# A change to a kernel

A Trainium2 kernel in raw Bass. Each change is traced through the code before it is run; then its result is given, and at the end why.

## The inputs

From the reference program:

~~~python
kernel_name = 'mk_conv_preact_d2_conv_nchw8_r2_1a1ac5'
~~~

The reference program's inputs, by name, type and shape:

~~~text
x: float32 [2, 8, 256, 512]
L0_conv_Wq: float32 [8, 256, 256]
L0_conv_bq: float32 [8, 256]
L0_conv_q_conv_w: float32 [8, 8, 1, 7]
L0_conv_q_conv_b: float32 [8]
L0_conv_Wk: float32 [8, 256, 256]
L0_conv_bk: float32 [8, 256]
L0_conv_k_conv_w: float32 [8, 8, 1, 7]
L0_conv_k_conv_b: float32 [8]
L0_conv_Wv: float32 [8, 256, 256]
L0_conv_bv: float32 [8, 256]
L0_conv_v_conv_w: float32 [8, 8, 1, 7]
L0_conv_v_conv_b: float32 [8]
L0_conv_Wo: float32 [8, 256, 256]
L0_conv_bo: float32 [8, 256]
L0_conv_o_conv_w: float32 [8, 8, 1, 1]
L0_conv_o_conv_b: float32 [8]
L1_conv_weight: float32 [8, 8, 3, 3]
L1_conv_bias: float32 [8]
~~~

## The kernel

This version passes the check below. Parts that the changes do not touch are left out, as marked.

~~~python
import math
from contextlib import ExitStack
import numpy as np
import concourse.bass as bass
from concourse import mybir
FP32 = mybir.dt.float32
BF16 = mybir.dt.bfloat16
ALU = mybir.AluOpType
ACT = mybir.ActivationFunctionType
AX = mybir.AxisListType
B, C, F, W = 2, 8, 256, 512
P = 128
HEADS = 8
DH = F // HEADS
GROUPS = 4
CPG = C // GROUPS
FH = F // P
QKV = 3 * F
# ... lines 19 to 23 left out
WIN_UNROLL = 4
WPAD = WINDOWS * OW
YROWS = WPAD + 2 * PAD
KR = P // C
OR = KR - 3
# ... lines 29 to 53 left out
        used = [(h, at, k) for h in range(h0, h0 + n) for at, k in taps[h].items()]
        r0 = min(min(at[0] for _, at, _ in used), F - KR)
        assert max(at[0] for _, at, _ in used) < r0 + KR
# ... lines 57 to 71 left out
ENTRIES = SPHERE_SIDE.shape[1] // OR
CHUNK = 36
CHUNKS = -(-ENTRIES // CHUNK)
# ... lines 75 to 77 left out
    for i, (h0, n, r0, shifts, _) in enumerate(SPHERE_BLOCKS):
# ... lines 79 to 98 left out
def constants():
    cos, sin = rope_tables()
    part = np.arange(P)
# ... lines 102 to 111 left out
def allocators(nc, ctx):
    def sb(name, shape, dt=FP32):
        return ctx.enter_context(nc.sbuf_tensor(name, shape, dt))
    def ps(name, shape):
        return ctx.enter_context(nc.psum_tensor(name, shape, FP32))
# ... lines 117 to 125 stand in the diff
        GT = CPG * FH
        x = sb("p_x", [P, B * C * FH, W])
        xh = sb("p_xh", [P, B * C * FH, W], BF16)
        xl = sb("p_xl", [P, B * C * FH, W], BF16)
        stats = sb("p_stats", [P, B * GROUPS, GT * 6])
# ... lines 131 to 144 left out
        bias = [sb(f"p_bias{s}", [P, 2, QKV // 2]) for s in range(2)]
        WT = W // P
        y = [sb(f"p_y{s}", [P, 2, QKV // 2]) for s in range(WT)]
        acc = [ps(f"p_acc{s}", [P, 2, 512]) for s in range(WT)]
# ... lines 149 to 153 left out
        ones_set = sem("p_ones_set")
# ... lines 155 to 161 left out
        normed = sem("p_normed")
        x_hi = sem("p_x_hi")
        x_lo = sem("p_x_lo")
        acc_full = [sem(f"p_acc_full{s}") for s in range(2)]
        y_ready = [sem(f"p_y_ready{s}") for s in range(WT)]
        y_out = [sem(f"p_y_out{s}") for s in range(WT)]
        ORDER = [(b, g) for g in range(GROUPS) for b in range(B)]
# ... lines 169 to 175 stand in the diff
                             T["x"][b, g * CPG:(g + 1) * CPG].rearrange("c (f p) w -> p (c f) w", p=P)).then_inc(x_in[k], 16)
            sp.wait_ge(zero_set, 1)
# ... lines 178 to 193 left out
        def _(act):
# ... lines 195 to 204 left out
            def high_part(i, cc):
                act.wait_ge(w_in[cc], 16 * (i + 1))
                act.wait_ge(acc_full[cc], 1 + i * B * WT)
                nc.scalar.activation(wh[cc][:], w[cc][:], ACT.Copy).then_inc(wh_done, 1)
# ... lines 209 to 219 left out
        def _(pool):
            nc.gpsimd.memset(ones[:], 1.0 / P).then_inc(ones_set, 1)
            nc.gpsimd.memset(zero[:], 0.0).then_inc(zero_set, 1)
            with pool.Fori(0, C // 2) as i:
                for cc in range(2):
                    pool.wait_ge(wh_done, 2 * i + cc + 1)
# ... lines 226 to 232 stand in the diff
                for t in range(GT):
                    nc.vector.bn_stats(stats[:, b * GROUPS + g, 6 * t:6 * t + 6], x[:, t0 + t, :]).then_inc(tile_stats, 1)
# ... lines 235 to 259 left out
            with v.Fori(0, C // 2) as i:
                for cc in range(2):
                    v.wait_ge(bias_in[cc], 16 * (i + 1))
                    for b in range(B):
                        for t in range(WT):
                            n = (i * 2 + cc) * B + b
                            v.wait_ge(acc_full[cc], 1 + (i * B + b) * WT + t + 1)
                            v.wait_ge(y_out[t], 1 + 16 * n)
# ... lines 268 to 274 stand in the diff
            nc.tensor.matmul(acc[WT - 1][:, 0, B * GROUPS:2 * B * GROUPS], ones[:], mv[:, :, 1], start=True, stop=False).then_inc(stat_sums, 1)
            pe.wait_ge(group_stats, B * GROUPS + 2)
            nc.tensor.matmul(acc[WT - 1][:, 0, B * GROUPS:2 * B * GROUPS], ones[:], dev2[:], start=False, stop=True).then_inc(stat_sums, 1)
# ... lines 278 to 296 left out
def convolve(nc, T, Y, QK, V):
    with ExitStack() as ctx:
        sb, ps, sem = allocators(nc, ctx)
        KF = 2 * FH
# ... lines 301 to 308 left out
        turned = [sb(f"c_turned{s}", [P, KF, W]) for s in range(2)]
# ... lines 310 to 316 left out
        acc_full = [sem(f"c_acc_full{s}") for s in range(WIN_UNROLL)]
        qk_read = [sem(f"c_qk_read{s}") for s in range(WIN_UNROLL)]
        v_read = [sem(f"c_v_read{s}") for s in range(WIN_UNROLL)]
        v_stored = [sem(f"c_v_stored{s}") for s in range(WIN_UNROLL)]
# ... lines 321 to 330 left out
        block = ctx.enter_context(nc.Block())
        @block.sync
        def _(sp):
# ... lines 334 to 344 left out
            for b in range(B):
                with sp.Fori(0, WINDOWS // WIN_UNROLL) as i:
                    for s in range(WIN_UNROLL):
                        sp.wait_ge(acc_full[s], 1 + b * TURNS + i)
                        sp.dma_start(win[s][:], Y[b, bass.ds((i * WIN_UNROLL + s) * OW, KW)].rearrange("w c f -> (w c) f")
# ... lines 350 to 356 stand in the diff
                    for s in range(WIN_UNROLL):
                        pe.wait_ge(win_in[s], 16 * (b * TURNS + i + 1))
                        pe.wait_ge(qk_read[s], 1 + b * TURNS + i)
                        pe.wait_ge(v_read[s], 1 + b * TURNS + i)
                        for kf in range(KF):
                            nc.tensor.matmul(acc_qk[s][:, kf * C * OW:(kf + 1) * C * OW], win[s][:, kf * P:(kf + 1) * P],
                                             band[:, kf // FH, :], start=True, stop=True)
                        nc.tensor.matmul(acc_v[s][0:C * OW, 0:F], band[:, 2, :], win[s][:, 2 * F:3 * F],
# ... lines 365 to 371 stand in the diff
                    v.wait_ge(lo_done, b * C)
                with v.Fori(0, WINDOWS // WIN_UNROLL) as i:
# ... lines 374 to 396 left out
        def _(pool):
            for b in range(B):
                for o in range(C):
                    n = b * C + o
                    tab = [t[:].rearrange("p k (a w) -> p k a w", a=1).broadcast_to([P, 2, FH, W]) for t in (cos, sin)]
                    pool.wait_ge(turn_done, n + 1)
                    mine = qk[:, :, o, 0:W].rearrange("p (k f) w -> p k f w", k=2)
                    nc.gpsimd.tensor_tensor(mine, mine, tab[0], ALU.mult).then_inc(cos_done, 1)
                    other = turned[n % 2][:].rearrange("p (k f) w -> p k f w", k=2)
# ... lines 406 to 412 stand in the diff
                    for s in range(WIN_UNROLL):
                        act.wait_ge(acc_full[s], 1 + b * TURNS + i + 1)
                        act.wait_ge(v_stored[s], 1 + 16 * (b * TURNS + i))
# ... lines 416 to 433 left out
                act.wait_ge(lo_stored[s], 16 * B * C // 2)
def attend(nc, T, QK, V, Z):
# ... lines 436 to 624 stand in the diff
        NB = F // KR
        U = 4
        wmix = sb("r_wmix", [P, P])
        bmix = sb("r_bmix", [P, 1])
# ... lines 629 to 631 left out
        x1 = [sb(f"r_x1{s}", [P, W]) for s in range(U)]
        stats = sb("r_stats", [P, B, NB, 6])
# ... lines 634 to 636 left out
        acc = [ps(f"r_acc{s}", [P, W]) for s in range(U)]
        sums = ps("r_sums", [P, 2, B])
        consts_in = sem("r_consts_in")
# ... lines 640 to 648 stand in the diff
        dve = sem("r_dve")
        std_ready = sem("r_std_ready")
        s_stored = sem("r_s_stored")
# ... lines 652 to 657 stand in the diff
            for r in range(KR):
                sp.dma_start(wmix[r * C:(r + 1) * C, r * C:(r + 1) * C], T["w_mix"]).then_inc(consts_in, 16)
                sp.dma_start(bmix[r * C:(r + 1) * C], T["b_mix"]).then_inc(consts_in, 16)
            sp.dma_start(group[:], T["same_group"]).then_inc(consts_in, 16)
            for b in range(B):
# ... lines 663 to 671 stand in the diff
        def _(pool):
# ... lines 673 to 686 stand in the diff
            pe.wait_ge(dve, 3)
# ... lines 688 to 707 stand in the diff
            nc.vector.tensor_copy(small[:, 0, :], sums[:, 0, :]).then_inc(dve, 1)
            nc.vector.tensor_tensor(small[:, 1, :], mv[:, :, 0], sums[:, 0, :], ALU.subtract).then_inc(dve, 1)
# ... lines 710 to 714 left out
            nc.vector.reciprocal(out[:, :, 0], small[:, 5, :]).then_inc(dve, 1)
            v.wait_ge(dve, 5)
# ... lines 717 to 728 stand in the diff
            act.wait_ge(dve, 4)
            nc.scalar.activation(small[:, 5, :], small[:, 4, :], ACT.Sqrt).then_inc(std_ready, 1)
            act.wait_ge(dve, 6)
# ... lines 732 to 738 stand in the diff
        M = OR * C
        side = sb("s_side", [P, CHUNKS * CHUNK * OR])
        centre = sb("s_centre", [P, CHUNKS * CHUNK * OR])
# ... lines 742 to 746 left out
        mat_h = sb("s_mat_h", [P, CHUNKS * CHUNK, M], BF16)
        mat_l = sb("s_mat_l", [P, CHUNKS * CHUNK, M], BF16)
        bias = sb("s_bias", [M, 1])
        norm = sb("s_norm", [P, B, 2])
        raw = [sb(f"s_raw{s}", [P, XROW]) for s in range(B)]
        xn = [sb(f"s_xn{s}", [P, XROW]) for s in range(B)]
# ... lines 753 to 766 stand in the diff
        xh_done = [sem(f"s_xh_done{s}") for s in range(B)]
        xl_done = [sem(f"s_xl_done{s}") for s in range(B)]
# ... lines 769 to 774 stand in the diff
        block = ctx.enter_context(nc.Block())
        def blocks(engine):
            for first, count in SPHERE_RUNS:
# ... lines 778 to 787 left out
        def _(sp):
# ... lines 789 to 799 left out
            for at, h0, n, r0, shifts, e0 in blocks(sp):
                c0, cols = span(shifts)
# ... lines 802 to 809 left out
        def _(pool):
            for at, h0, n, r0, shifts, e0 in blocks(pool):
                for b in range(B):
                    pool.wait_ge(y_ready[b], at + 1)
                    pool.dma_start(out[b, :, bass.ds(h0, n)].rearrange("c h w -> h c w"),
                                   y[b][0:n * C]).then_inc(y_stored[b], 16)
            for b in range(B):
                pool.wait_ge(y_stored[b], 16 * BLOCKS)
        @block.scalar
        def _(act):
# ... lines 820 to 828 stand in the diff
                    act.wait_ge(raw_in[b], 16 * (at + 1))
                    act.wait_ge(xl_done[b], at)
                    nc.scalar.activation(xn[b][:, 0:cols], raw[b][:, 0:cols], ACT.Identity, bias=norm[:, b, 1:2],
                                         scale=norm[:, b, 0:1]).then_inc(xn_done[b], 1)
                    act.wait_ge(xn_done[b], at + 1)
                    act.wait_ge(acc_full[b], at)
# ... lines 835 to 841 stand in the diff
                    nc.vector.tensor_tensor(l_[0:k, o, :].rearrange("p (s c) -> p s c", c=C),
                                            w_[0:k, o, :].unsqueeze(1).broadcast_to([k, KR, C]),
# ... lines 844 to 853 stand in the diff
                    v.wait_ge(xh_done[b], at + 1)
                    nc.vector.tensor_tensor(xl[b][:, 0:cols], xn[b][:, 0:cols], xh[b][:, 0:cols], ALU.subtract).then_inc(xl_done[b], 1)
                for b in range(B):
# ... lines 857 to 859 left out
                    nc.vector.scalar_tensor_tensor(y[b][0:n * C], acc[b][0:n * C, :], bias[0:n * C], res[b][0:n * C],
                                                   ALU.add, ALU.add).then_inc(y_ready[b], 1)
        @block.tensor
        def _(pe):
# ... lines 864 to 876 stand in the diff
                    pe.wait_ge(y_ready[b], at)
                    for j, s in enumerate(shifts):
                        c0 = s - min(shifts)
# ... lines 880 to 883 left out
                        last = nc.tensor.matmul(acc[b][0:M, :], lo, xh[b][:, c0:c0 + W], start=False, stop=j == len(shifts) - 1)
                    last.then_inc(acc_full[b], 1)
def program(nc, T, out):
    def dram(name, shape, dt=FP32):
        return nc.dram_tensor(name, shape, dt).ap()
    Y = dram("Y", (B, YROWS, C, QKV))
    QK = dram("QK", (B, C, 2, 2, F, W), BF16)
    V = dram("V", (B, C, WPAD, F))
    Z = dram("Z", (B, F, C, W))
    X1 = dram("X1", (B, F, C, XROW))
    S = dram("S", (P, B, 2))
# ... lines 895 to 921 left out
    T, ins = {}, {}
# ... lines 923 to 925 left out
        T[name] = nc.dram_tensor("in_" + name, v.shape, mybir.dt.from_np(v.dtype), kind="ExternalInput").ap()
# ... lines 927 to 929 left out
~~~

## The check

Each version is built for the chip and then run in the instruction-level simulator with its race detector on. The run must end, and the outputs must be finite and agree with the reference within bounds. A version can fail by a data race, a semaphore race, a deadlock, NaN or inf, wrong values, a read of memory that it has not written, or a refusal by the build. The simulator fills memory that was never written with NaN and refuses most reads of bytes that still belong to an earlier tile.

## Change 1, to the kernel above

~~~diff
--- before.py
+++ after.py
@@ -117,9 +117,11 @@
     def sem(name):
         return ctx.enter_context(nc.semaphore(name))
     return sb, ps, sem
-def primed(engine, sems):
+def used(n):
+    return not isinstance(n, int) or n > 0
+def primed(engine, sems, n):
     for s in sems:
-        engine.sem_inc(s, 1)
+        engine.sem_inc(s, n)
 def project(nc, T, Y):
     with ExitStack() as ctx:
         sb, ps, sem = allocators(nc, ctx)
@@ -169,7 +171,7 @@
         block = ctx.enter_context(nc.Block())
         @block.sync
         def _(sp):
-            primed(sp, y_out)
+            primed(sp, y_out, 1)
             for k, (b, g) in enumerate(ORDER):
                 t0 = (b * C + g * CPG) * FH
                 sp.dma_start(x[:, t0:t0 + GT, :],
@@ -226,7 +228,7 @@
                     nc.gpsimd.tensor_tensor(wl[cc][:], w[cc][:], wh[cc][:], ALU.subtract).then_inc(w_split, 1)
         @block.vector
         def _(v):
-            primed(v, y_ready)
+            primed(v, y_ready, 1)
             for k, (b, g) in enumerate(ORDER):
                 t0 = (b * C + g * CPG) * FH
                 v.wait_ge(x_in[k], 16)
@@ -268,7 +270,7 @@
                             nc.vector.tensor_tensor(y[t][:], acc[t][:, :, 0:QKV // 2], bias[cc][:], ALU.add).then_inc(y_ready[t], 1)
         @block.tensor
         def _(pe):
-            primed(pe, acc_full)
+            primed(pe, acc_full, 1)
             pe.wait_ge(ones_set, 1)
             pe.wait_ge(group_stats, B * GROUPS)
             nc.tensor.matmul(acc[WT - 1][:, 0, 0:B * GROUPS], ones[:], mv[:, :, 0], start=True, stop=True)
@@ -350,7 +352,7 @@
                                      ).then_inc(win_in[s], 16)
         @block.tensor
         def _(pe):
-            primed(pe, acc_full)
+            primed(pe, acc_full, 1)
             pe.wait_ge(consts_in, 16 * NCONST)
             for b in range(B):
                 with pe.Fori(0, WINDOWS // WIN_UNROLL) as i:
@@ -365,7 +367,7 @@
                                          start=True, stop=True).then_inc(acc_full[s], 1)
         @block.vector
         def _(v):
-            primed(v, qk_read)
+            primed(v, qk_read, 1)
             v.wait_ge(consts_in, 16 * NCONST)
             for b in range(B):
                 if b:
@@ -406,7 +408,7 @@
                     nc.gpsimd.tensor_tensor(other, other, tab[1], ALU.mult).then_inc(sin_done, 1)
         @block.scalar
         def _(act):
-            primed(act, v_read + v_stored)
+            primed(act, v_read + v_stored, 1)
             act.wait_ge(consts_in, 16 * NCONST)
             for b in range(B):
                 with act.Fori(0, WINDOWS // WIN_UNROLL) as i:
@@ -436,189 +438,290 @@
     with ExitStack() as ctx:
         sb, ps, sem = allocators(nc, ctx)
         QT = W // P
-        PB = 4
-        HB = B * HEADS
-        STEPS = HB * QT
+        STEPS = HEADS * QT
+        CHANNELS = 2
+        UNITS = B * CHANNELS
+        ITERATIONS = C // CHANNELS
+        DV = DH + 1
+        KROWS = 3 * DH
+        SHIFTED = KROWS + 2
+        PROBS = 2
+        PARTS = 4
         ident = sb("a_ident", [P, P])
-        q = [sb(f"a_q{s}", [P, HEADS, W], BF16) for s in range(B)]
-        k = [sb(f"a_k{s}", [P, HEADS, W], BF16) for s in range(B)]
-        v = [sb(f"a_v{s}", [P, QT, F]) for s in range(B)]
-        wo = sb("a_wo", [P, FH, F])
-        bo = sb("a_bo", [P, FH])
-        negmax = sb("a_negmax", [P, 2 * QT])
-        total = sb("a_total", [P, 2 * QT])
-        inverse = sb("a_inverse", [P, 2 * QT])
-        prob = [sb(f"a_prob{s}", [P, W]) for s in range(PB)]
-        probT = [sb(f"a_probT{s}", [P, QT, W]) for s in range(2)]
-        o = [sb(f"a_o{s}", [P, QT, F]) for s in range(B)]
+        ident16 = sb("a_ident16", [P, P], BF16)
+        o = [sb(f"a_o{s}", [P, QT, F]) for s in range(2)]
+        q = [sb(f"a_q{u}", [SHIFTED, HEADS, W], BF16) for u in range(UNITS)]
+        k = [sb(f"a_k{u}", [SHIFTED, HEADS, W], BF16) for u in range(UNITS)]
+        v = [sb(f"a_v{s}", [P, QT, F]) for s in range(2)]
+        vp = [sb(f"a_vp{s}", [P, QT * HEADS, DV + DH], BF16) for s in range(2)]
+        wo = [sb(f"a_wo{s}", [P, FH, F]) for s in range(CHANNELS)]
+        bo = [sb(f"a_bo{s}", [P, FH]) for s in range(CHANNELS)]
+        negmax = [sb(f"a_negmax{u}", [P, STEPS]) for u in range(UNITS)]
+        maxparts = [sb(f"a_maxparts{u}", [P, 2 * HEADS, QT], BF16) for u in range(UNITS)]
+        maxrows = [sb(f"a_maxrows{u}", [2 * HEADS, W], BF16) for u in range(UNITS)]
+        prob = [sb(f"a_prob{s}", [P, QT, W]) for s in range(PROBS)]
+        ph = [sb(f"a_ph{s}", [P, QT, W], BF16) for s in range(PARTS)]
+        pl = [sb(f"a_pl{s}", [P, QT, W], BF16) for s in range(PARTS)]
+        inverse = [sb(f"a_inverse{s}", [P, QT]) for s in range(2)]
         oT = sb("a_oT", [P, FH, W])
         z = [sb(f"a_z{s}", [P, W]) for s in range(FH)]
-        score = [ps(f"a_score{s}", [P, W]) for s in range(PB)]
-        turn = [ps(f"a_turn{s}", [P, QT, P]) for s in range(2)]
-        mix = ps("a_mix", [P, 2, QT, DH])
+        row = [ps(f"a_row{s}", [P, W]) for s in range(2)]
+        col = [ps(f"a_col{s}", [P, W]) for s in range(2)]
+        mix = [ps(f"a_mix{s}", [P, QT, DV]) for s in range(2)]
+        turned = ps("a_turned", [2 * HEADS, W])
         out = ps("a_out", [P, W])
         const_in = sem("a_const_in")
-        qk_in = [sem(f"a_qk_in{s}") for s in range(B)]
-        v_in = [sem(f"a_v_in{s}") for s in range(B)]
-        wo_in = sem("a_wo_in")
-        score_full = sem("a_score_full")
+        ident16_set = sem("a_ident16_set")
+        ones_set = sem("a_ones_set")
+        qk_in = [sem(f"a_qk_in{u}") for u in range(UNITS)]
+        max_in = [sem(f"a_max_in{u}") for u in range(UNITS)]
+        v_in = [sem(f"a_v_in{s}") for s in range(2)]
+        wo_in = [sem(f"a_wo_in{s}") for s in range(CHANNELS)]
+        v_hi = sem("a_v_hi")
+        v_lo = sem("a_v_lo")
+        row_full = sem("a_row_full")
         max_done = sem("a_max_done")
+        max_hi = sem("a_max_hi")
+        max_split = sem("a_max_split")
+        max_turned = sem("a_max_turned")
+        max_kept = sem("a_max_kept")
+        col_full = sem("a_col_full")
         exp_done = sem("a_exp_done")
-        turned = sem("a_turned")
-        kept = [sem(f"a_kept{s}") for s in range(2)]
+        hi_act = sem("a_hi_act")
+        hi_dve = sem("a_hi_dve")
+        lo_dve = sem("a_lo_dve")
+        lo_pool = sem("a_lo_pool")
         mixed = sem("a_mixed")
         inverted = sem("a_inverted")
-        normed = [sem(f"a_normed{s}") for s in range(B)]
-        out_full = [sem(f"a_out_full{s}") for s in range(B)]
-        out_kept = [sem(f"a_out_kept{s}") for s in range(B)]
+        normed = sem("a_normed")
+        out_full = sem("a_out_full")
+        out_kept = sem("a_out_kept")
         z_stored = [sem(f"a_z_stored{s}") for s in range(FH)]
-        QK_LOADS = 8
-        TURN_LAG = 3
-        MIX_AT = {QT * (hh + 1) + 1: hh for hh in range(HB)}
-        TAIL_AT = {QT * HEADS * (s + 1) + 5 + 2 * j: (s, j) for s in range(B) for j in range(4)}
-        LAST = STEPS + TURN_LAG + 16
+        QK_LOADS = 6
+        HI_ACT, LO_DVE, LO_POOL = 3, 1, 3
+        SPLIT = STEPS
+        EXP = STEPS + 7
+        MIX = EXP + 2 * QT + 1
+        NORM = MIX + QT
+        TAIL = NORM + (HEADS - 1) * QT + 3
+        BODY = UNITS * STEPS
+        assert TAIL + 2 * 2 * FH + 2 < BODY
+        def pipeline(engine, ops):
+            at = [[f for p, f in ops if p == t] for t in range(2 * BODY)]
+            for t in range(BODY):
+                for f in at[t]:
+                    f(0)
+            with engine.Fori(0, ITERATIONS - 1) as i:
+                for t in range(BODY):
+                    for f in at[BODY + t]:
+                        f(i)
+                    for f in at[t]:
+                        f(i + 1)
+            for t in range(BODY, 2 * BODY):
+                for f in at[t]:
+                    f(ITERATIONS - 1)
+        def steps(first, emit, kinds=range(QT)):
+            return [(STEPS * u + first + t, lambda i, u=u, t=t: emit(i, u, t // QT, t % QT))
+                    for u in range(UNITS) for t in range(STEPS) if t % QT in kinds]
+        def heads(first, emit):
+            return [(STEPS * u + first + QT * h, lambda i, u=u, h=h: emit(i, u, h)) for u in range(UNITS) for h in range(HEADS)]
+        def units(first, emit):
+            return [(STEPS * u + first, lambda i, u=u: emit(i, u)) for u in range(UNITS)]
+        def tails(first, emit, kinds=range(2 * FH)):
+            return [(STEPS * u + first + 2 * j, lambda i, u=u, j=j: emit(i, u, j)) for u in range(UNITS) for j in kinds]
         block = ctx.enter_context(nc.Block())
         @block.sync
         def _(sp):
             sp.dma_start(ident[:], T["ident"]).then_inc(const_in, 16)
-            with sp.Fori(0, C) as i:
-                for s in range(B):
-                    sp.wait_ge(normed[s], 1 + i * HEADS)
-                    src = QK[s, bass.ds(i, 1)].rearrange("a p k f w -> (a p) k f w")
-                    for r in range(2):
-                        for part in range(2):
-                            row = (2 * r + part) * DH
-                            sp.dma_start(q[s][row:row + DH], src[part, 0].rearrange("(h d) w -> d h w", d=DH)).then_inc(qk_in[s], 16)
-                            row = (2 * part + r) * DH
-                            sp.dma_start(k[s][row:row + DH], src[part, 1].rearrange("(h d) w -> d h w", d=DH)).then_inc(qk_in[s], 16)
-                    sp.dma_start(v[s][:], V[s, bass.ds(i, 1), 0:W].rearrange("a (t p) f -> p (a t) f", p=P)).then_inc(v_in[s], 16)
-                    if s == 0:
-                        sp.wait_ge(out_kept[1], 1 + 4 * i)
-                        sp.dma_start(wo[:], T["w_o"][bass.ds(i, 1)].rearrange("a (h p) f -> p (a h) f", p=P)).then_inc(wo_in, 16)
-                        sp.dma_start(bo[:], T["b_o"][bass.ds(i, 1)].rearrange("a p h -> p (a h)")).then_inc(wo_in, 16)
+            def load(i):
+                for u in range(UNITS):
+                    s, c, unit = u % B, CHANNELS * i + u // B, UNITS * i + u
+                    if used(unit - UNITS + 1):
+                        sp.wait_ge(col_full, STEPS * (unit - UNITS + 1))
+                    src = QK[s, bass.ds(c, 1)].rearrange("a p k (h d) w -> p k (a d) h w", d=DH)
+                    for r, (qpart, kpart) in enumerate(((0, 0), (0, 1), (1, 0))):
+                        sp.dma_start(q[u][r * DH:(r + 1) * DH], src[qpart, 0]).then_inc(qk_in[u], 16)
+                        sp.dma_start(k[u][r * DH:(r + 1) * DH], src[kpart, 1]).then_inc(qk_in[u], 16)
+                    if used(unit - 1):
+                        sp.wait_ge(v_lo, unit - 1)
+                    sp.dma_start(v[u % 2][:], V[s, bass.ds(c, 1), 0:W].rearrange("a (t p) f -> p (a t) f", p=P)).then_inc(v_in[u % 2], 16)
+                    if s == B - 1:
+                        if used(unit - UNITS + 1):
+                            sp.wait_ge(out_kept, 2 * FH * (unit - UNITS + 1))
+                        sp.dma_start(wo[u // B][:], T["w_o"][bass.ds(c, 1)].rearrange("a (h p) f -> p (a h) f", p=P)).then_inc(wo_in[u // B], 16)
+                        sp.dma_start(bo[u // B][:], T["b_o"][bass.ds(c, 1)].rearrange("a p h -> p (a h)")).then_inc(wo_in[u // B], 16)
+            load(0)
+            with sp.Fori(1, ITERATIONS) as i:
+                load(i)
         @block.tensor
         def _(pe):
-            primed(pe, [mixed, turned])
             pe.wait_ge(const_in, 16)
-            def scores(i, t):
-                s, h, qt = t // (HEADS * QT), t // QT % HEADS, t % QT
-                if t % (HEADS * QT) == 0:
-                    pe.wait_ge(qk_in[s], 16 * QK_LOADS * (i + 1))
-                pe.wait_ge(exp_done, 1 + i * STEPS + max(t - PB + 1, 0))
-                nc.tensor.matmul(score[t % PB][:], q[s][:, h, qt * P:(qt + 1) * P], k[s][:, h, :],
-                                 start=True, stop=True).then_inc(score_full, 1)
-            def turn_probs(i, t):
-                pe.wait_ge(exp_done, 1 + i * STEPS + t + 1)
-                pe.wait_ge(kept[t % 2], 1 + i * (STEPS // 2) + t // 2)
+            pe.wait_ge(ident16_set, 1)
+            pe.wait_ge(ones_set, UNITS)
+            def row_scores(i, u, h, qt):
+                step = BODY * i + STEPS * u + QT * h + qt
+                if h == 0 and qt == 0:
+                    pe.wait_ge(qk_in[u], 16 * QK_LOADS * (i + 1))
+                if used(step - 1):
+                    pe.wait_ge(max_done, step - 1)
+                nc.tensor.matmul(row[qt % 2][:], q[u][0:KROWS, h, qt * P:(qt + 1) * P], k[u][0:KROWS, h, :],
+                                 start=True, stop=True).then_inc(row_full, 1)
+            def turn_max(i, u):
+                unit = UNITS * i + u
+                pe.wait_ge(max_split, unit + 1)
+                if used(unit):
+                    pe.wait_ge(max_kept, unit)
+                for qt in range(QT):
+                    last = nc.tensor.matmul(turned[:, qt * P:(qt + 1) * P], maxparts[u][:, :, qt], ident16[:], start=True, stop=True)
+                last.then_inc(max_turned, 1)
+            def col_scores(i, u, h, kt):
+                step = BODY * i + STEPS * u + QT * h + kt
+                if h == 0 and kt == 0:
+                    pe.wait_ge(max_in[u], 16 * (i + 1))
+                if used(step - 1):
+                    pe.wait_ge(exp_done, step - 1)
+                nc.tensor.matmul(col[kt % 2][:], k[u][:, h, kt * P:(kt + 1) * P], q[u][:, h, :],
+                                 start=True, stop=True).then_inc(col_full, 1)
+            def mix_step(i, u, h, qt):
+                head = HEADS * (UNITS * i + u) + h
+                if qt == 0:
+                    if h == 0:
+                        pe.wait_ge(v_lo, UNITS * i + u + 1)
+                    pe.wait_ge(lo_dve, LO_DVE * (head + 1))
+                    pe.wait_ge(lo_pool, LO_POOL * (head + 1))
+                    if used(head - 1):
+                        pe.wait_ge(normed, head - 1)
+                at = slice(qt * P, (qt + 1) * P)
                 for kt in range(QT):
-                    last = nc.tensor.transpose(turn[t % 2][:, kt, :], prob[t % PB][:, kt * P:(kt + 1) * P], ident[:])
-                last.then_inc(turned, 1)
-            def mix_head(i, hh):
-                s, h = hh // HEADS, hh % HEADS
-                if h == 0:
-                    pe.wait_ge(v_in[s], 16 * (i + 1))
-                for par in range(2):
-                    pe.wait_ge(kept[par], 1 + i * (STEPS // 2) + (hh + 1) * QT // 2)
-                if hh >= 2:
-                    pe.wait_ge(normed[(hh - 2) // HEADS], 1 + i * HEADS + (hh - 2) % HEADS + 1)
-                for qt in range(QT):
-                    for kt in range(QT):
-                        last = nc.tensor.matmul(mix[:, hh % 2, qt, :], probT[hh % 2][:, kt, qt * P:(qt + 1) * P],
-                                                v[s][:, kt, h * DH:(h + 1) * DH], start=kt == 0, stop=kt == QT - 1)
+                    vpart = vp[u % 2][:, kt * HEADS + h, :]
+                    nc.tensor.matmul(mix[h % 2][:, qt, :], ph[h % PARTS][:, kt, at], vpart[:, 0:DV], start=kt == 0, stop=False)
+                    nc.tensor.matmul(mix[h % 2][:, qt, 0:DH], ph[h % PARTS][:, kt, at], vpart[:, DV:], start=False, stop=False)
+                    last = nc.tensor.matmul(mix[h % 2][:, qt, :], pl[h % PARTS][:, kt, at], vpart[:, 0:DV],
+                                            start=False, stop=kt == QT - 1)
                 last.then_inc(mixed, 1)
-            def tail(i, s, j):
+            def tail(i, u, j):
+                unit = UNITS * i + u
                 if j == 0:
-                    pe.wait_ge(normed[s], 1 + (i + 1) * HEADS)
-                    pe.wait_ge(out_kept[1 - s], 1 + 4 * (i + s))
-                else:
-                    pe.wait_ge(out_kept[s], 1 + 4 * i + j)
+                    pe.wait_ge(normed, HEADS * (unit + 1))
+                if used(2 * FH * unit + j):
+                    pe.wait_ge(out_kept, 2 * FH * unit + j)
                 if j < FH:
                     for qt in range(QT):
-                        last = nc.tensor.transpose(out[:, qt * P:(qt + 1) * P], o[s][:, qt, j * P:(j + 1) * P], ident[:])
+                        last = nc.tensor.transpose(out[:, qt * P:(qt + 1) * P], o[u % 2][:, qt, j * P:(j + 1) * P], ident[:])
                 else:
                     fo = j - FH
-                    pe.wait_ge(wo_in, 32 * (i + 1))
+                    if fo == 0:
+                        pe.wait_ge(wo_in[u // B], 32 * (i + 1))
                     for fh in range(FH):
-                        last = nc.tensor.matmul(out[:], wo[:, fh, fo * P:(fo + 1) * P], oT[:, fh, :],
+                        last = nc.tensor.matmul(out[:], wo[u // B][:, fh, fo * P:(fo + 1) * P], oT[:, fh, :],
                                                 start=fh == 0, stop=fh == FH - 1)
-                last.then_inc(out_full[s], 1)
-            with pe.Fori(0, C) as i:
-                for t in range(LAST):
-                    if t < STEPS:
-                        scores(i, t)
-                    if 0 <= t - TURN_LAG < STEPS:
-                        turn_probs(i, t - TURN_LAG)
-                    if t - TURN_LAG in MIX_AT:
-                        mix_head(i, MIX_AT[t - TURN_LAG])
-                    if t - TURN_LAG in TAIL_AT:
-                        tail(i, *TAIL_AT[t - TURN_LAG])
-        def keep(engine, copy, i, t):
-            engine.wait_ge(turned, 1 + i * STEPS + t + 1)
-            hh, qt = t // QT, t % QT
-            if qt < 2:
-                engine.wait_ge(mixed, 1 + i * HB + max(hh - 1, 0))
-            copy(probT[hh % 2][:, :, qt * P:(qt + 1) * P], turn[t % 2][:]).then_inc(kept[t % 2], 1)
+                last.then_inc(out_full, 1)
+            pipeline(pe, steps(0, row_scores) + units(SPLIT + 1, turn_max) + steps(EXP, col_scores) + steps(MIX, mix_step)
+                     + tails(TAIL, tail))
         @block.vector
         def _(ve):
-            primed(ve, normed + kept[1:] + [inverted])
-            def norm_head(i, hh):
-                s, h, c0 = hh // HEADS, hh % HEADS, hh % 2 * QT
-                ve.wait_ge(exp_done, 1 + i * STEPS + (hh + 1) * QT)
-                nc.vector.reciprocal(inverse[:, c0:c0 + QT], total[:, c0:c0 + QT]).then_inc(inverted, 1)
-                ve.wait_ge(inverted, 1 + i * HB + hh + 1)
-                ve.wait_ge(mixed, 1 + i * HB + hh + 1)
-                if h == 0:
-                    ve.wait_ge(out_kept[s], 1 + 4 * i)
-                nc.vector.tensor_tensor(o[s][:, :, h * DH:(h + 1) * DH], mix[:, hh % 2],
-                                        inverse[:, c0:c0 + QT].unsqueeze(2).broadcast_to([P, QT, DH]),
-                                        ALU.mult).then_inc(normed[s], 1)
-            with ve.Fori(0, C) as i:
-                for t in range(LAST):
-                    if t < STEPS:
-                        ve.wait_ge(score_full, i * STEPS + t + 1)
-                        nc.vector.reduce_max(negmax[:, t % (2 * QT):t % (2 * QT) + 1], score[t % PB][:], AX.X,
-                                             negate=True).then_inc(max_done, 1)
-                    if 0 <= t - TURN_LAG < STEPS and (t - TURN_LAG) % 2:
-                        keep(ve, nc.vector.tensor_copy, i, t - TURN_LAG)
-                    if t - TURN_LAG - 1 in MIX_AT:
-                        norm_head(i, MIX_AT[t - TURN_LAG - 1])
+            ve.wait_ge(const_in, 16)
+            nc.vector.tensor_copy(ident16[:], ident[:]).then_inc(ident16_set, 1)
+            for u in range(UNITS):
+                nc.vector.memset(k[u][KROWS:SHIFTED], 1.0).then_inc(ones_set, 1)
+            for s in range(2):
+                nc.vector.memset(vp[s][:, :, DH:DV], 1.0).then_inc(ones_set, 1)
+            def row_max(i, u, h, qt):
+                step = BODY * i + STEPS * u + QT * h + qt
+                ve.wait_ge(row_full, step + 1)
+                nc.vector.reduce_max(negmax[u][:, QT * h + qt:QT * h + qt + 1], row[qt % 2][:], AX.X, negate=True).then_inc(max_done, 1)
+            def split_max(i, u):
+                unit = UNITS * i + u
+                high, low = (maxparts[u][:, n * HEADS:(n + 1) * HEADS, :].rearrange("p h t -> p (h t)") for n in range(2))
+                ve.wait_ge(max_done, STEPS * (unit + 1))
+                nc.vector.tensor_copy(high, negmax[u][:]).then_inc(max_hi, 1)
+                ve.wait_ge(max_hi, unit + 1)
+                nc.vector.tensor_tensor(low, negmax[u][:], high, ALU.subtract).then_inc(max_split, 1)
+            def high_part(i, u, h, kt):
+                head = HEADS * (UNITS * i + u) + h
+                ve.wait_ge(exp_done, QT * head + kt + 1)
+                nc.vector.tensor_copy(ph[h % PARTS][:, kt, :], prob[h % PROBS][:, kt, :]).then_inc(hi_dve, 1)
+            def low_part(i, u, h, kt):
+                head = HEADS * (UNITS * i + u) + h
+                ve.wait_ge(hi_act, HI_ACT * head + kt + 1)
+                nc.vector.tensor_tensor(pl[h % PARTS][:, kt, :], prob[h % PROBS][:, kt, :], ph[h % PARTS][:, kt, :],
+                                        ALU.subtract).then_inc(lo_dve, 1)
+            def invert(i, u, h):
+                ve.wait_ge(mixed, QT * (HEADS * (UNITS * i + u) + h + 1))
+                nc.vector.reciprocal(inverse[h % 2][:].unsqueeze(2), mix[h % 2][:, :, DH:DV]).then_inc(inverted, 1)
+            def norm(i, u, h):
+                unit, head = UNITS * i + u, HEADS * (UNITS * i + u) + h
+                if h == 0 and used(unit - 1):
+                    ve.wait_ge(out_full, 2 * FH * (unit - 2) + FH)
+                ve.wait_ge(inverted, head + 1)
+                nc.vector.tensor_tensor(o[u % 2][:, :, h * DH:(h + 1) * DH], mix[h % 2][:, :, 0:DH],
+                                        inverse[h % 2][:].unsqueeze(2).broadcast_to([P, QT, DH]), ALU.mult).then_inc(normed, 1)
+            pipeline(ve, steps(0, row_max) + units(SPLIT, split_max) + steps(EXP + 1, high_part, kinds=(3,))
+                     + steps(EXP + 2, low_part, kinds=(0,)) + heads(NORM, invert) + heads(NORM + 1, norm))
         @block.scalar
         def _(act):
-            primed(act, out_kept + z_stored + kept[:1] + [exp_done])
-            def keep_out(i, s, j):
-                act.wait_ge(out_full[s], 4 * i + j + 1)
+            act.wait_ge(ones_set, UNITS + 2)
+            def v_high(i, u):
+                unit = UNITS * i + u
+                act.wait_ge(v_in[u % 2], 16 * (UNITS // 2 * i + u // 2 + 1))
+                if used(unit - 1):
+                    act.wait_ge(mixed, STEPS * (unit - 1))
+                nc.scalar.activation(vp[u % 2][:, :, 0:DH], v[u % 2][:].rearrange("p t (h d) -> p (t h) d", d=DH), ACT.Copy).then_inc(v_hi, 1)
+            def keep_max(i, u):
+                unit = UNITS * i + u
+                act.wait_ge(max_turned, unit + 1)
+                nc.scalar.activation(maxrows[u][:], turned[:], ACT.Copy).then_inc(max_kept, 1)
+            def load_max(i, u):
+                act.wait_ge(max_kept, UNITS * i + u + 1)
+                act.dma_start(q[u][KROWS:SHIFTED], maxrows[u][:]).then_inc(max_in[u], 16)
+            def exp(i, u, h, kt):
+                head = HEADS * (UNITS * i + u) + h
+                if kt == 0:
+                    if used(head - PROBS + 1):
+                        act.wait_ge(lo_dve, LO_DVE * (head - PROBS + 1))
+                        act.wait_ge(lo_pool, LO_POOL * (head - PROBS + 1))
+                    if used(head - PARTS + 1):
+                        act.wait_ge(mixed, QT * (head - PARTS + 1))
+                act.wait_ge(col_full, QT * head + kt + 1)
+                nc.scalar.activation(prob[h % PROBS][:, kt, :], col[kt % 2][:], ACT.Exp).then_inc(exp_done, 1)
+            def high_part(i, u, h, kt):
+                head = HEADS * (UNITS * i + u) + h
+                act.wait_ge(exp_done, QT * head + kt + 1)
+                nc.scalar.activation(ph[h % PARTS][:, kt, :], prob[h % PROBS][:, kt, :], ACT.Copy).then_inc(hi_act, 1)
+            def keep_out(i, u, j):
+                unit = UNITS * i + u
+                act.wait_ge(out_full, 2 * FH * unit + j + 1)
                 if j < FH:
-                    nc.scalar.activation(oT[:, j, :], out[:], ACT.Copy).then_inc(out_kept[s], 1)
+                    nc.scalar.activation(oT[:, j, :], out[:], ACT.Copy).then_inc(out_kept, 1)
                 else:
-                    if j == FH:
-                        act.wait_ge(wo_in, 32 * (i + 1))
-                    act.wait_ge(z_stored[j - FH], 1 + 16 * (2 * i + s))
-                    nc.scalar.activation(z[j - FH][:], out[:], ACT.Identity, bias=bo[:, j - FH:j - FH + 1]).then_inc(out_kept[s], 1)
-            def store_z(i, s, j):
-                if j >= FH:
-                    fo = j - FH
-                    act.wait_ge(out_kept[s], 1 + 4 * i + j + 1)
-                    act.dma_start(Z[s, fo * P:(fo + 1) * P, bass.ds(i, 1)].rearrange("f a w -> f (a w)"),
-                                  z[fo][:]).then_inc(z_stored[fo], 16)
-            with act.Fori(0, C) as i:
-                for t in range(LAST):
-                    if t < STEPS:
-                        hh = t // QT
-                        act.wait_ge(max_done, i * STEPS + t + 1)
-                        act.wait_ge(turned, 1 + i * STEPS + max(t - PB + 1, 0))
-                        if t % QT == 0:
-                            act.wait_ge(inverted, 1 + i * HB + max(hh - 1, 0))
-                        nc.scalar.activation(prob[t % PB][:], score[t % PB][:], ACT.Exp,
-                                             bias=negmax[:, t % (2 * QT):t % (2 * QT) + 1],
-                                             accum_out=total[:, t % (2 * QT):t % (2 * QT) + 1]).then_inc(exp_done, 1)
-                    if 0 <= t - TURN_LAG < STEPS and (t - TURN_LAG) % 2 == 0:
-                        keep(act, lambda to, frm: nc.scalar.activation(to, frm, ACT.Copy), i, t - TURN_LAG)
-                    if t - TURN_LAG - 1 in TAIL_AT:
-                        keep_out(i, *TAIL_AT[t - TURN_LAG - 1])
-                    if t - TURN_LAG - 2 in TAIL_AT:
-                        store_z(i, *TAIL_AT[t - TURN_LAG - 2])
+                    if used(unit):
+                        act.wait_ge(z_stored[j - FH], 16 * unit)
+                    nc.scalar.activation(z[j - FH][:], out[:], ACT.Identity, bias=bo[u // B][:, j - FH:j - FH + 1]).then_inc(out_kept, 1)
+            def store_z(i, u, j):
+                unit, fo = UNITS * i + u, j - FH
+                act.wait_ge(out_kept, 2 * FH * unit + j + 1)
+                act.dma_start(Z[u % B, fo * P:(fo + 1) * P, bass.ds(CHANNELS * i + u // B, 1)].rearrange("f a w -> f (a w)"),
+                              z[fo][:]).then_inc(z_stored[fo], 16)
+            pipeline(act, units(SPLIT + 2, keep_max) + units(SPLIT + 3, load_max) + units(EXP - 2, v_high) + steps(EXP, exp)
+                     + steps(EXP + 1, high_part, kinds=(0, 1, 2))
+                     + tails(TAIL + 1, keep_out) + tails(TAIL + 2, store_z, kinds=range(FH, 2 * FH)))
             for fo in range(FH):
-                act.wait_ge(z_stored[fo], 1 + 16 * B * C)
+                act.wait_ge(z_stored[fo], 16 * B * C)
+        @block.gpsimd
+        def _(pool):
+            def v_low(i, u):
+                pool.wait_ge(v_hi, UNITS * i + u + 1)
+                nc.gpsimd.tensor_tensor(vp[u % 2][:, :, DV:], v[u % 2][:].rearrange("p t (h d) -> p (t h) d", d=DH),
+                                        vp[u % 2][:, :, 0:DH], ALU.subtract).then_inc(v_lo, 1)
+            def low_part(i, u, h, kt):
+                head = HEADS * (UNITS * i + u) + h
+                if kt < HI_ACT:
+                    pool.wait_ge(hi_act, HI_ACT * head + kt + 1)
+                else:
+                    pool.wait_ge(hi_dve, head + 1)
+                nc.gpsimd.tensor_tensor(pl[h % PARTS][:, kt, :], prob[h % PROBS][:, kt, :], ph[h % PARTS][:, kt, :],
+                                        ALU.subtract).then_inc(lo_pool, 1)
+            pipeline(pool, units(EXP - 1, v_low) + steps(EXP + 2, low_part, kinds=(1, 2, 3)))
 def residual(nc, T, Z, X1, S):
     with ExitStack() as ctx:
         sb, ps, sem = allocators(nc, ctx)
@@ -640,9 +743,9 @@
         wzero = sem("r_wzero")
         z_in = [sem(f"r_z_in{s}") for s in range(U)]
         x_in = [sem(f"r_x_in{s}") for s in range(U)]
-        acc_full = [sem(f"r_acc_full{s}") for s in range(U)]
-        x1_ready = [sem(f"r_x1_ready{s}") for s in range(U)]
-        stats_done = [sem(f"r_stats_done{s}") for s in range(U)]
+        acc_full = sem("r_acc_full")
+        x1_ready = sem("r_x1_ready")
+        stats_done = sem("r_stats_done")
         x1_stored = [sem(f"r_x1_stored{s}") for s in range(U)]
         aggregated = sem("r_aggregated")
         summed = sem("r_summed")
@@ -652,6 +755,8 @@
         NCONST = 2 * KR + 1
         STORES = 3
         block = ctx.enter_context(nc.Block())
+        def before(b, i, s):
+            return b * NB + i * U + s
         @block.sync
         def _(sp):
             sp.wait_ge(wzero, 1)
@@ -663,9 +768,9 @@
                 with sp.Fori(0, NB // U) as i:
                     for s in range(U):
                         rows = bass.ds((i * U + s) * KR, KR)
-                        sp.wait_ge(acc_full[s], 1 + b * (NB // U) + i)
+                        sp.wait_ge(acc_full, U + before(b, i, s) - U + 1)
                         sp.dma_start(z[s][:], Z[b, rows].rearrange("h c w -> (h c) w")).then_inc(z_in[s], 16)
-                        sp.wait_ge(x1_ready[s], 1 + b * (NB // U) + i)
+                        sp.wait_ge(x1_ready, U + before(b, i, s) - U + 1)
                         sp.dma_start(x[s][:],
                                      T["x"][b, :, rows].rearrange("c h w -> h c w")).then_inc(x_in[s], 16)
         @block.gpsimd
@@ -673,14 +778,14 @@
             nc.gpsimd.memset(wmix[:], 0.0).then_inc(wzero, 1)
         @block.tensor
         def _(pe):
-            primed(pe, acc_full)
+            primed(pe, [acc_full], U)
             pe.wait_ge(consts_in, 16 * NCONST)
             for b in range(B):
                 with pe.Fori(0, NB // U) as i:
                     for s in range(U):
                         pe.wait_ge(z_in[s], 16 * (b * (NB // U) + i + 1))
-                        pe.wait_ge(x1_ready[s], 1 + b * (NB // U) + i)
-                        nc.tensor.matmul(acc[s][:], wmix[:], z[s][:], start=True, stop=True).then_inc(acc_full[s], 1)
+                        pe.wait_ge(x1_ready, U + before(b, i, s) - U + 1)
+                        nc.tensor.matmul(acc[s][:], wmix[:], z[s][:], start=True, stop=True).then_inc(acc_full, 1)
             pe.wait_ge(aggregated, B)
             nc.tensor.matmul(sums[:, 0, :], group[:], mv[:, :, 0], start=True, stop=True)
             nc.tensor.matmul(sums[:, 1, :], group[:], mv[:, :, 1], start=True, stop=False).then_inc(summed, 1)
@@ -688,20 +793,19 @@
             nc.tensor.matmul(sums[:, 1, :], group[:], small[:, 2, :], start=False, stop=True).then_inc(summed, 1)
         @block.vector
         def _(v):
-            primed(v, x1_ready)
+            primed(v, [x1_ready], U)
             v.wait_ge(consts_in, 16 * NCONST)
             for b in range(B):
                 with v.Fori(0, NB // U) as i:
                     for s in range(U):
                         turn = b * (NB // U) + i
-                        v.wait_ge(acc_full[s], 1 + turn + 1)
+                        v.wait_ge(acc_full, U + before(b, i, s) + 1)
                         v.wait_ge(x_in[s], 16 * (turn + 1))
-                        v.wait_ge(x1_stored[s], 1 + 16 * STORES * turn)
-                        nc.vector.scalar_tensor_tensor(x1[s][:], acc[s][:], bmix[:], x[s][:], ALU.add, ALU.add).then_inc(x1_ready[s], 1)
-                        v.wait_ge(x1_ready[s], 1 + turn + 1)
-                        nc.vector.bn_stats(stats[:, b, bass.ds(i * U + s, 1), :].rearrange("p a n -> p (a n)"), x1[s][:]).then_inc(stats_done[s], 1)
-            for s in range(U):
-                v.wait_ge(stats_done[s], B * NB // U)
+                        v.wait_ge(x1_stored[s], U + 16 * STORES * turn)
+                        nc.vector.scalar_tensor_tensor(x1[s][:], acc[s][:], bmix[:], x[s][:], ALU.add, ALU.add).then_inc(x1_ready, 1)
+                        v.wait_ge(x1_ready, U + before(b, i, s) + 1)
+                        nc.vector.bn_stats(stats[:, b, bass.ds(i * U + s, 1), :].rearrange("p a n -> p (a n)"), x1[s][:]).then_inc(stats_done, 1)
+            v.wait_ge(stats_done, B * NB)
             for b in range(B):
                 nc.vector.bn_aggr(mv[:, b, :], stats[:, b].rearrange("p n s -> p (n s)")).then_inc(aggregated, 1)
             v.wait_ge(summed, 1)
@@ -717,12 +821,12 @@
             nc.vector.scalar_tensor_tensor(out[:, :, 1], small[:, 0, :], -1.0, out[:, :, 0], ALU.mult, ALU.mult).then_inc(dve, 1)
         @block.scalar
         def _(act):
-            primed(act, x1_stored)
+            primed(act, x1_stored, U)
             for b in range(B):
                 with act.Fori(0, NB // U) as i:
                     for s in range(U):
                         rows = bass.ds((i * U + s) * KR, KR)
-                        act.wait_ge(x1_ready[s], 1 + b * (NB // U) + i + 1)
+                        act.wait_ge(x1_ready, U + before(b, i, s) + 1)
                         for to, frm, n in ((PAD_L, 0, W), (0, W - PAD_L, PAD_L), (PAD_L + W, 0, PAD_R)):
                             act.dma_start(X1[b, rows, :, to:to + n].rearrange("h c w -> (h c) w"),
                                           x1[s][:, frm:frm + n]).then_inc(x1_stored[s], 16)
@@ -732,7 +836,7 @@
             act.dma_start(S, out[:]).then_inc(s_stored, 16)
             act.wait_ge(s_stored, 16)
             for s in range(U):
-                act.wait_ge(x1_stored[s], 1 + 16 * STORES * B * NB // U)
+                act.wait_ge(x1_stored[s], U + 16 * STORES * B * NB // U)
 def sphere(nc, T, X1, S, out):
     with ExitStack() as ctx:
         sb, ps, sem = allocators(nc, ctx)
@@ -753,14 +857,14 @@
         xh = [sb(f"s_xh{s}", [P, XROW], BF16) for s in range(B)]
         xl = [sb(f"s_xl{s}", [P, XROW], BF16) for s in range(B)]
         res = [sb(f"s_res{s}", [M, W]) for s in range(B)]
-        y = [sb(f"s_y{s}", [M, W]) for s in range(B)]
+        y = [sb(f"s_y{s}", [P, W]) for s in range(B)]
         made = [ps(f"s_made{s}", [P, CHUNK * OR]) for s in range(4)]
         acc = [ps(f"s_acc{s}", [P, W]) for s in range(B)]
         consts_in = sem("s_consts_in")
         l_ready = sem("s_l_ready")
-        made_full = [sem(f"s_made_full{s}") for s in range(4)]
-        mat_hi = [sem(f"s_mat_hi{s}") for s in range(4)]
-        mat_lo = [sem(f"s_mat_lo{s}") for s in range(4)]
+        made_full = sem("s_made_full")
+        mat_hi = sem("s_mat_hi")
+        mat_lo = sem("s_mat_lo")
         raw_in = [sem(f"s_raw_in{s}") for s in range(B)]
         res_in = [sem(f"s_res_in{s}") for s in range(B)]
         xn_done = [sem(f"s_xn_done{s}") for s in range(B)]
@@ -769,6 +873,7 @@
         acc_full = [sem(f"s_acc_full{s}") for s in range(B)]
         y_ready = [sem(f"s_y_ready{s}") for s in range(B)]
         y_stored = [sem(f"s_y_stored{s}") for s in range(B)]
+        MADE = 4
         KS = 2 * 3 * KR
         KC = 3 * KR
         NCONST = 3 + 9 + OR + 1
@@ -820,9 +925,9 @@
             act.wait_ge(consts_in, 16 * NCONST)
             with act.Fori(0, CHUNKS) as i:
                 for o in range(C):
-                    act.wait_ge(made_full[o % 4], i * (C // 4) + o // 4 + 1)
+                    act.wait_ge(made_full, i * C + o + 1)
                     nc.scalar.activation(mat_h[:, bass.ds(i * CHUNK, CHUNK), o::C].rearrange("p e h -> p (e h)"),
-                                         made[o % 4][:], ACT.Copy).then_inc(mat_hi[o % 4], 1)
+                                         made[o % 4][:], ACT.Copy).then_inc(mat_hi, 1)
             for at, h0, n, r0, shifts, e0 in blocks(act):
                 c0, cols = span(shifts)
                 for b in range(B):
@@ -835,7 +940,7 @@
                     nc.scalar.activation(xh[b][:, 0:cols], xn[b][:, 0:cols], ACT.Copy).then_inc(xh_done[b], 1)
         @block.vector
         def _(v):
-            primed(v, mat_lo)
+            primed(v, [mat_lo], MADE)
             v.wait_ge(consts_in, 16 * NCONST)
             for o in range(C):
                 for k, w_, l_ in ((KS, w_side, l_side), (KC, w_centre, l_centre)):
@@ -844,10 +949,10 @@
                                             slot[0:k].unsqueeze(2).broadcast_to([k, KR, C]), ALU.mult).then_inc(l_ready, 1)
             with v.Fori(0, CHUNKS) as i:
                 for o in range(C):
-                    v.wait_ge(mat_hi[o % 4], i * (C // 4) + o // 4 + 1)
+                    v.wait_ge(mat_hi, i * C + o + 1)
                     at = bass.ds(i * CHUNK, CHUNK)
                     nc.vector.tensor_tensor(mat_l[:, at, o::C].rearrange("p e h -> p (e h)"), made[o % 4][:],
-                                            mat_h[:, at, o::C].rearrange("p e h -> p (e h)"), ALU.subtract).then_inc(mat_lo[o % 4], 1)
+                                            mat_h[:, at, o::C].rearrange("p e h -> p (e h)"), ALU.subtract).then_inc(mat_lo, 1)
             for at, h0, n, r0, shifts, e0 in blocks(v):
                 c0, cols = span(shifts)
                 for b in range(B):
@@ -864,13 +969,12 @@
             pe.wait_ge(l_ready, 2 * C)
             with pe.Fori(0, CHUNKS) as i:
                 for o in range(C):
-                    pe.wait_ge(mat_lo[o % 4], 1 + i * (C // 4) + o // 4)
+                    pe.wait_ge(mat_lo, MADE + i * C + o - MADE + 1)
                     cols = bass.ds(i * (CHUNK * OR), CHUNK * OR)
                     nc.tensor.matmul(made[o % 4][:], l_side[0:KS, o, :], side[0:KS, cols], start=True, stop=False)
                     nc.tensor.matmul(made[o % 4][:], l_centre[0:KC, o, :], centre[0:KC, cols],
-                                     start=False, stop=True).then_inc(made_full[o % 4], 1)
-            for s in range(4):
-                pe.wait_ge(mat_lo[s], 1 + CHUNKS * C // 4)
+                                     start=False, stop=True).then_inc(made_full, 1)
+            pe.wait_ge(mat_lo, MADE + CHUNKS * C)
             for at, h0, n, r0, shifts, e0 in blocks(pe):
                 for b in range(B):
                     pe.wait_ge(xl_done[b], at + 1)
~~~

### Trace

1. Inventory.
 - `primed` gains a count; `used(n)` is new. The project and convolve calls pass 1.
 - `attend` is rewritten: 4 units (2 batches × 2 channels) per iteration, 4 iterations, a `pipeline` helper. PSUM: `row`×2, `col`×2, `mix`×2, `turned`, `out`. GpSimd now works. New SBUF: `vp`, `maxparts`, `maxrows`, `ph`, `pl`, `ident16`.
 - `residual`: `acc_full`, `x1_ready` and `stats_done` become single semaphores, primed by U=4 where primed; `x1_stored` is primed by 4.
 - `sphere`: `made_full`, `mat_hi` and `mat_lo` become single; `mat_lo` is primed by 4; `y` is [P, W].

2. Space. PSUM needs 2+2+2+1+1 = 8 banks if each tensor takes a bank. Do the 528-byte `mix` tensors share one? In `sphere`, `made` is 36·13·4 = 1872 bytes, four in a row and each a one-bank matmul target, which works only if tensors start on banks. So `mix[0]` and `mix[1]` lie apart and 8 banks fit. SBUF per partition: q and k 64 KiB, prob/ph/pl 48 KiB, o and v 16 KiB, vp 8.1 KiB, wo, maxrows, oT and z 4 KiB each, small tensors about 2 KiB. The sum is near 154 KiB, far below 208 KiB.

3. Shapes and sums. Rows 0..95 hold q parts (0,0,1) against k parts (0,1,0): hi·hi, hi·lo, lo·hi. The lo·lo product is dropped, about 2^-18 relative. Rows 96 and 97 of q get the high and low negated max, and k there is 1.0 by `memset(k[u][KROWS:SHIFTED], 1.0)`. `maxrows` row n·8+h flows into `q[96+n, h, :]`; [16,512] and [2,8,512] hold equal counts in equal order. The store of `y[b][0:n*C]` into an h c w view has the same kind of shape mismatch. `maxparts[u][:, :, qt]` is [128,16], so `turned[:, qt*P:...]` is [16,128] with queries as columns. An error in the split max cancels, since column DH of `mix` sums the same probabilities.

4. Slot positions: STEPS=32, SPLIT=32, EXP=39, MIX=48, NORM=52, TAIL=83, BODY=128. The assert gives 93 < 128. The last position is 96+83+2+6=187 < 256, so no operation is lost. Each step kind occupies every slot once, and the counts rise in emission order.

5. Can `used` skip a needed wait, or produce a bad threshold? Units 0..3 at i=0 in the prologue are ints. Inside `Fori`, stage BODY+t holds only late operations of units 2 and 3: for unit 2, `norm` waits `out_full` ≥ 4·0+2 = 2, which is unit 0's two transposes of `o[0]`. For i+1, unit ≥ 4, so `STEPS*(unit-3)` ≥ 32. The last trip uses ints from i=3. No negative threshold appears.

6. q and k reload. Unit 4 waits `col_full` ≥ 32, all columns of unit 0; `row_scores` of unit 0 are earlier on the PE. Does `load_max` overwrite rows 96..97 too soon? It follows `max_kept`, then `max_turned`, `max_split`, the new rows, `qk_in` and that same `col_full` wait. The same chain orders reuse of `maxparts`, `negmax` and `maxrows`; the old DMA from `maxrows` is covered because PE waited on `max_in[u]` before `col_full`. Six DMAs give 96 per trip, and the PE waits for the full `16 * QK_LOADS * (i + 1)`, so no partial completion is taken as whole.

7. v and vp. Unit 2 reloads `v[0]` after `v_lo` ≥ 1. `v_high` of unit 2 waits `mixed` ≥ 32, unit 0's 32 mix steps. `v_low` follows `v_hi`. Who writes the ones column before PE reads it? DVE memsets 5 and 6; ACT waits `ones_set` ≥ 6, then `v_hi`, `v_lo`, PE. PE's own `ones_set` ≥ 4 covers only the k memsets, which come first on the FIFO Vector queue.

8. Probabilities. Head 2 rewrites `prob[0]` after `lo_dve` ≥ 1 and `lo_pool` ≥ 3. ACT's and DVE's high reads of head 0 lie behind these: pool kt=3 waits `hi_dve` ≥ 1, kt=2 waits `hi_act` ≥ 3. Head 4 rewrites `ph[0]` after `mixed` ≥ 4, and DVE and Pool inherit this through `exp_done` and `hi_act`. PE's two low waits cover every `ph` and `pl` slice. For head 31 the thresholds are `lo_dve` 32 and `lo_pool` 96, consistent.

9. Mix groups. For each qt the first write covers 33 columns with start, then adds to 0:32, then to 33. The Trainium skill's PSUM page says a start clears bits over the whole bank; the four qt groups run one after another, so a finished group loses only bits, not data. Bank `mix[h%2]` is rewritten after `normed` ≥ head-1, so head-2 was read. DVE reads start only at `mixed` ≥ 4(head+1), when this bank's writes are complete. `row`, `col` and `turned` have waits at step-1, step-1 and unit, which free the right bank.

10. Tail. `out` rewrites wait `out_kept` ≥ 4·unit+j. `oT` is rewritten after the next unit's `out_full`, behind the earlier PE reads. `wo[0]` is reloaded in unit 5 after `out_kept` ≥ 8, both users done. `bo` reaches ACT through PE's `wo_in` wait and `out_full`. `z_stored` ≥ 16·unit, final 16·16 = 256, equals 16 units.

11. Deadlock? `mix_step` at 48+4h needs Pool at 44+4h and norm at 45+4h. Exp at 39+4h needs mix at 35+4h. PE turn at 33 needs DVE at 32; ACT at 34 needs PE at 33. SP: unit 5 q/k needs slot 102 and, behind unit 4's v wait, unit 2's `v_lo` at 102, for use at 160. Unit 5's v waits slot 134, its wo slot 122; unit 6's v waits 166, and unit 7's q/k follow it for use at 224. Every wait points to an earlier slot, or to a producer in the same slot (row, column, and the copy behind `max_hi`) that waits only on earlier ones. No cycle.

12. Residual. With n = b·16+4i+s, `U + before - U + 1` = n+1. At n=0..3 the prime of 4 suffices; n=4 needs 5, so matmul 0 is complete; n=31 needs 32, so 28 operations are complete, up to index 27. Each merged semaphore is incremented by one engine in order. `stats_done` 32 = B·NB. `x1_stored` waits 4+48·turn, matching its prime.

13. Sphere. `mat_lo` at n=4 needs 5, so slot 0 is freed. The final 4+CHUNKS·8 includes all. `made_full` and `mat_hi` use i·8+o+1; o%4 equals n%4. `y` rows are used as `0:n*C`, within 128.

14. Legality. GpSimd touches only SBUF; the k memset starts at partition 96; matmul operands are bf16 pairs or fp32 pairs; DVE subtracts SBUF inputs both starting at partition 0. Omitted lines may hold another `primed` call, which cannot be judged.

15. Weighing. No fault was followed to a failure. The riskiest new access is the DMA into `q[u][KROWS:SHIFTED]`, closed by `sp.wait_ge(col_full, STEPS * (unit - UNITS + 1))` and `pe.wait_ge(max_in[u], 16 * (i + 1))`. The forecast is a pass; the residual risk is a builder rule or an ordering the simulator judges more strictly.

Verdict before the run: it passes the check (chance of passing: 82 in 100).

### Result

The version passed the check.

## Why change 1 passed

A near version failed with a data race:

~~~text
RaceCondition: Single-core race (core 0)
WRITE(r_z0) without proper synchronization with prior op READ(r_z0) which is PE instruction #8716, but this WRITE is only synchronized with PE instructions through #8715. The current op is SDMA packets on HWDGE queue of SP (qSPDynamicHW) engines 0,1,2,3,4,5,6,7,8,9,10,11,12,13,14,15 (#375 on engine 0).
Prior Instruction I-11686 :  PE Matmult wait:S[r_x1_ready]>=R[PE_tmp_11683] out=[dt.float32@r_acc0_set:[[512, 128], [1, 512]]] in=[dt.float32@r_z0_set:[[512, 128], [1, 512]], dt.float32@r_wmix_set:[[128, 128], [1, 128]]] start_tensor_calc=True stop_tensor_calc=True tile_size=(128, 128) tile_position=(0, 0)  update:S[r_acc_full]++1
[cut]
~~~

From that version to this one (the hunks that bear on the fault; 3 others are left out):

~~~diff
--- before.py
+++ after.py
@@ -769,7 +769,7 @@
                     for s in range(U):
                         rows = bass.ds((i * U + s) * KR, KR)
-                        sp.wait_ge(acc_full, U + 1 + before(b, i, s) - U)
+                        sp.wait_ge(acc_full, U + before(b, i, s) - U + 1)
                         sp.dma_start(z[s][:], Z[b, rows].rearrange("h c w -> (h c) w")).then_inc(z_in[s], 16)
-                        sp.wait_ge(x1_ready, U + 1 + before(b, i, s) - U)
+                        sp.wait_ge(x1_ready, U + before(b, i, s) - U + 1)
                         sp.dma_start(x[s][:],
                                      T["x"][b, :, rows].rearrange("c h w -> h c w")).then_inc(x_in[s], 16)
@@ -779,5 +779,5 @@
         @block.tensor
         def _(pe):
-            primed(pe, [acc_full], U + 1)
+            primed(pe, [acc_full], U)
             pe.wait_ge(consts_in, 16 * NCONST)
             for b in range(B):
@@ -785,5 +785,5 @@
                     for s in range(U):
                         pe.wait_ge(z_in[s], 16 * (b * (NB // U) + i + 1))
-                        pe.wait_ge(x1_ready, U + 1 + before(b, i, s) - U)
+                        pe.wait_ge(x1_ready, U + before(b, i, s) - U + 1)
                         nc.tensor.matmul(acc[s][:], wmix[:], z[s][:], start=True, stop=True).then_inc(acc_full, 1)
             pe.wait_ge(aggregated, B)
@@ -794,5 +794,5 @@
         @block.vector
         def _(v):
-            primed(v, [x1_ready], U + 1)
+            primed(v, [x1_ready], U)
             v.wait_ge(consts_in, 16 * NCONST)
             for b in range(B):
@@ -941,5 +941,5 @@
         @block.vector
         def _(v):
-            primed(v, [mat_lo], MADE + 1)
+            primed(v, [mat_lo], MADE)
             v.wait_ge(consts_in, 16 * NCONST)
             for o in range(C):
@@ -970,10 +970,10 @@
             with pe.Fori(0, CHUNKS) as i:
                 for o in range(C):
-                    pe.wait_ge(mat_lo, MADE + 1 + i * C + o - MADE)
+                    pe.wait_ge(mat_lo, MADE + i * C + o - MADE + 1)
                     cols = bass.ds(i * (CHUNK * OR), CHUNK * OR)
                     nc.tensor.matmul(made[o % 4][:], l_side[0:KS, o, :], side[0:KS, cols], start=True, stop=False)
                     nc.tensor.matmul(made[o % 4][:], l_centre[0:KC, o, :], centre[0:KC, cols],
                                      start=False, stop=True).then_inc(made_full, 1)
-            pe.wait_ge(mat_lo, MADE + 1 + CHUNKS * C)
+            pe.wait_ge(mat_lo, MADE + CHUNKS * C)
             for at, h0, n, r0, shifts, e0 in blocks(pe):
                 for b in range(B):
~~~

The easiest place to break was the merged counters in `residual`. For load n, `before(b, i, s)` is n, and `z[s]` was last read by matmul n-4. The wait `sp.wait_ge(acc_full, U + before(b, i, s) - U + 1)` asks for n+1. With `primed(pe, [acc_full], U)` supplying 4, load 4 needs 5, so matmul 0 must have completed. In general n-3 matmuls are complete, the last being index n-4.

The near version kept the threshold n+1, written `U + 1 + before(b, i, s) - U`, but primed 5. The prime alone then met load 4's wait, and every load from load 4 on was released one matmul early. The message says this: the WRITE of `r_z0` collides with the READ by PE instruction #8716 and is synchronized only through #8715. The prior instruction is the matmul that updates `r_acc_full`.

`x1_ready` and `mat_lo` have the same form. Their primes of U and `MADE` leave no surplus, whereas 5 would have left one.

The rule comes from the code and the message: prime plus completed operations must reach the threshold only once the slot's last reader is done. One in-order engine increments each merged counter, so its value names a prefix of operations.

On a chip. No chip run of this version is shown, and a pass in the simulator leaves that open.

The trace in hindsight. The forecast was right. Step 12 decided it: "n=4 needs 5, so matmul 0 is complete", with the prime of 4; recounted, load 31 needs 32, hence 28 matmuls, through index 27. Step 13 did the same for `mat_lo`.

Step 4 is false in "Each step kind occupies every slot once": `high_part` and `low_part` run only for selected `kinds`, and `heads`, `units` and `tails` also leave slots empty; the full step kinds do fill the slots. The counts still rise in order.

Step 5 misplaces its example. The `norm` wait runs only for h = 0, which for unit 2 is slot 64 + 53 = 117, below BODY = 128, so it is not in stage BODY+t. Its threshold of 2 is right. The h = 0 `norm` in stage BODY+t is unit 3's, at slot 149, and at i = 0 it waits for 4·1 + 2 = 6, so no negative threshold appears there either.

Step 15 named the DMA into `q[u][KROWS:SHIFTED]` as riskiest; its closing waits hold. The pass settles, for the simulator, the builder rules and the row-major shape match of steps 3 and 14. Step 2 inferred bank starts from `made`.

To carry over. When per-slot semaphores are merged into one primed counter, compute prime plus completed operations at the first reuse of a slot: with U slots, operation U must need at least one real completion beyond the prime.
